# A change to a kernel

A Trainium2 kernel in raw Bass. Each change is traced through the code before it is run; then its result is given, and at the end why.

## The inputs

From the reference program:

~~~python
kernel_name = 'mk_adaln_d1_jaxref_r8_e7e124'
~~~

The reference program's inputs, by name, type and shape:

~~~text
L0_attn_hidden_states: float32 [8, 256, 128]
L0_attn_ln1_g: float32 [128]
L0_attn_ln1_b: float32 [128]
L0_attn_wq: float32 [128, 128]
L0_attn_bq: float32 [128]
L0_attn_wk: float32 [128, 128]
L0_attn_bk: float32 [128]
L0_attn_wv: float32 [128, 128]
L0_attn_bv: float32 [128]
L0_attn_wproj: float32 [128, 128]
L0_attn_bproj: float32 [128]
L0_attn_ln2_g: float32 [128]
L0_attn_ln2_b: float32 [128]
L0_attn_w1: float32 [128, 512]
L0_attn_b1: float32 [512]
L0_attn_w2: float32 [512, 128]
L0_attn_b2: float32 [128]
L0_ffn_Wg: float32 [8, 128, 128]
L0_ffn_Wu: float32 [8, 128, 128]
L0_ffn_Wd: float32 [8, 128, 128]
L0_ffn_Wr: float32 [128, 8]
L0_ffn_temperature: float32 [1]
L0_c: float32 [8, 128]
L0_wmod: float32 [128, 768]
~~~

## The kernel

This version passes the check below. Parts that the changes do not touch are left out, as marked.

~~~python
import struct
from contextlib import ExitStack
import concourse.bass as bass
from concourse import mybir
from concourse.alu_op_type import AluOpType as ALU
F32 = mybir.dt.float32
BF16 = mybir.dt.bfloat16
F32R = mybir.dt.float32r
ACT = mybir.ActivationFunctionType
AX_X = mybir.AxisListType.X
P = 128
B, S, D = 8, 256, 128
TPB = S // P
NT = B * TPB
NH, HD = 16, 8
H2 = NH // 2
WIN = 64
PAD = WIN // 4
LINE = S + 2 * PAD
TERMS = 6
DEEP = 3
ROWS = HD * TERMS
MROWS = ROWS + 2
VC = 2 * HD
FF = 4
E = 8
GT = 4
NG = NT // GT
GW = GT * P
# ... lines 30 to 39 left out
def build(nc, x, wqkvp, w1, w2, wg, wu, wd, wr, temp, c_t, wmod, cols, rows, ident, alpha, vmask,
          earlier, out):
    ctx = ExitStack()
    def sb(name, shape, dt=F32):
        return ctx.enter_context(nc.sbuf_tensor(name, shape, dt))
    def sem(name):
        return ctx.enter_context(nc.semaphore(name))
# ... lines 47 to 50 left out
    def after(s, n):
        return (max(n, 0) if isinstance(n, int) else n) + ahead_by.get(s.name, 0)
# ... lines 53 to 56 left out
    with ctx:
# ... lines 58 to 70 left out
        idf = sb("idf", [P, P])
# ... lines 72 to 91 left out
        x1t = [sb(f"x1t{i}", [P, LINE]) for i in range(2)]
# ... lines 93 to 103 stand in the diff
        ctxn = sb("ctxn", [P, 2, 2, D])
# ... lines 105 to 111 stand in the diff
        rc = [sb(f"rc{i}", [P, NT, E, E]) for i in range(2)]
        rsm = [sb(f"rsm{i}", [P, NT]) for i in range(3)]
        sg = [sb(f"sg{i}", [P, GW]) for i in range(2)]
        acc = sb("acc", [P, GT, D])
        fin = sb("fin", [P, GT, D])
        with ExitStack() as attention:
            vb = [attention.enter_context(nc.sbuf_tensor(f"vb{i}", [P, 2, NH, 2, 2, VC], F32)) for i in range(2)]
# ... lines 119 to 132 stand in the diff
        c_loaded, small_loaded, wa_loaded = sem("c_loaded"), sem("small_loaded"), sem("wa_loaded")
        late_loaded = sem("late_loaded")
        consts = sem("consts")
        consts_pool = sem("consts_pool")
        ones_ready = sem("ones_ready")
# ... lines 138 to 145 left out
        x1t_ready = sem("x1t_ready")
# ... lines 147 to 160 stand in the diff
        norm_step = sem("norm_step")
        ctx_done, ctxt_ready = sem("ctx_done"), sem("ctxt_ready")
        proj_done, att_ready = sem("proj_done"), sem("att_ready")
# ... lines 164 to 183 left out
        ahead = [att_ready, ctxt_ready, proj_done, ctx_done, norm_step, exp_done, pv_done, pvs_ready, pt_done,
# ... lines 185 to 196 left out
        block = ctx.enter_context(nc.Block())
        def group_normed(b):
            return b - (B - NG + 1) if b >= B - NG + 1 else None
        @block.sync
# ... lines 201 to 206 stand in the diff
                                      (0, 3, 1, parts[:, :, 1, :]),
# ... lines 208 to 231 stand in the diff
            sp.dma_start(wms[:], wmod.rearrange("p (c d) -> p c d", c=6)).then_inc(c_loaded, 16)
            for dst, src in ((col, cols), (row, rows.rearrange("o (r d) -> o r d", r=2).broadcast_to([P, 2, D])),
                             (idf, ident)):
                sp.dma_start(dst[:], src).then_inc(small_loaded, 16)
            sp.dma_start(xs[:, 2:NT], x_v[:, 2:NT]).then_inc(x_rest, 16)
            sp.dma_start(wa[:], wqkvp.rearrange("p (c d) -> p c d", c=4)).then_inc(wa_loaded, 16)
# ... lines 238 to 248 stand in the diff
                                 (wgs, wg.rearrange("p (e i) -> p e i", e=E)),
# ... lines 250 to 253 left out
                    sp.dma_start(dst[:], src).then_inc(late_loaded, 16)
# ... lines 255 to 265 stand in the diff
                step(b)
            out_v = out.rearrange("b (k p) d -> p (b k) d", p=P)
            with sp.Fori(0, NG) as g:
                sp.wait_ge(fin_step, after(fin_step, 2 * g + 2))
                apart(sp)
                sp.dma_start(out_v[:, ds(GT * g, GT)], fin[:]).then_inc(out_stored, 16)
            sp.wait_ge(out_stored, after(out_stored, 16 * NG))
        @block.tensor
        def _(pe):
            def keep_busy(n):
                for _ in range(n):
                    pe.matmul(psv[:, S:2 * S], ones[:, 0:P], ones[:], start=True, stop=True)
# ... lines 278 to 280 left out
            def transpose_x(b):
                pe.wait_ge(ln_dve, after(ln_dve, 14 * (b + 1)))
                for k in range(TPB):
                    m = pe.transpose(w0b[:, k * P:(k + 1) * P], x1h[:, k, :], idf[:])
                m.then_inc(xt_done, 1)
            def project_qk(b):
                n = b % 2
                pe.wait_ge(x1t_ready, after(x1t_ready, 2 * (b + 1)))
                pe.matmul(w0b[:, 0:LINE], wa[:, 0, :], x1t[n][:], start=True, stop=True)
                pe.matmul(w1b[:, 0:LINE], wa[:, 1, :], x1t[n][:], start=True, stop=True
                          ).then_inc(qk_done, 1)
            def project_v(b, eo):
                n = b % 2
                pe.wait_ge(x1v_ready, after(x1v_ready, b + 1))
                for sel in range(2):
                    j, at = 2 * eo + sel, 32 * eo + P * sel
# ... lines 297 to 361 stand in the diff
            def gather_context(b):
                pe.wait_ge(norm_step, after(norm_step, 6 * (b + 1)))
                for eo in range(2):
                    for half in range(2):
                        at = 32 * eo + WIN * half
                        dst = w1b[:, at:at + 2 * P].rearrange("p (s q) -> p s q", s=2)[:, :, 0:WIN]
# ... lines 368 to 370 left out
            def project_out(b):
                pe.wait_ge(ctxt_ready, after(ctxt_ready, b + 1))
                for k in range(TPB):
                    m = pe.matmul(w1b[:, k * P:(k + 1) * P], ctxt[:, k * P:(k + 1) * P], wa[:, 3, :],
                                  start=True, stop=True)
# ... lines 376 to 396 stand in the diff
                          ).then_inc(w1_done, 1)
            for s in ahead:
# ... lines 399 to 419 left out
            modulation(7, bk[1])
            pe.wait_ge(qk_ready, after(qk_ready, 4))
            transpose_x(1)
            project_qk(1)
            pe.wait_ge(qk_ready, after(qk_ready, 8))
# ... lines 425 to 507 stand in the diff
            def second(g, c):
                if c == 0 and g:
                    pe.wait_ge(comb_step, after(comb_step, 3 * g - 2))
                pe.wait_ge(gelu_done, after(gelu_done, FF * g + c + 1))
# ... lines 512 to 515 left out
            def turn_normed(g, bank):
                pe.wait_ge(ln3_step, after(ln3_step, 13 * (g + 1)))
                if g < 2:
                    pe.wait_ge(h2t_ready, after(h2t_ready, NG))
                for k in range(GT):
                    m = pe.transpose(bank[:, k * P:(k + 1) * P], xh2[g % 2][:, k, :], idf[:])
                m.then_inc(t3_done, 1)
# ... lines 523 to 549 left out
            for g in range(NG):
                for c in range(FF):
                    if g < NG - 1:
                        first(g + 1, c)
                    second(g, c)
                    if c == 2 and g == NG - 1:
                        router(1)
# ... lines 557 to 563 stand in the diff
            for u in range(E * NG):
# ... lines 565 to 576 left out
        def _(act):
            def copy_mod(b, bank):
                act.wait_ge(mod_done, after(mod_done, b + 1))
                act.activation(modb[:, ds(b, 1), CA, :], bank[:, 0:D], ACT.Identity, bias=1.0).then_inc(mod_ready, 1)
                act.activation(modb[:, ds(b, 1), SA:, :], bank[:, D:4 * D], ACT.Copy).then_inc(mod_ready, 1)
            def copy_xt(b):
# ... lines 583 to 588 stand in the diff
                pads = x1t[n][:].rearrange("p (a c) -> p a c", a=2)
                act.activation(pads[:, 0, 0:PAD], ends[:, 0, :], ACT.Identity, bias=col[:, LN1B:LN1B + 1],
                               scale=col[:, LN1G:LN1G + 1])
                act.activation(pads[:, 1, LINE // 2 - PAD:], ends[:, 1, :], ACT.Identity,
                               bias=col[:, LN1B:LN1B + 1], scale=col[:, LN1G:LN1G + 1]).then_inc(x1t_ready, 1)
# ... lines 594 to 601 stand in the diff
                               ).then_inc(qk_ready, 1)
                act.activation(qk[:, 1, :], w1b[:, 0:LINE], ACT.Identity, bias=col[:, BK:BK + 1]
                               ).then_inc(qk_ready, 1)
                act.activation(parts[:, 0, 1, :], w1b[:, 0:LINE], ACT.Identity, bias=col[:, BK:BK + 1]
                               ).then_inc(qk_ready, 1)
            def copy_v(b):
                n = b % 2
                act.wait_ge(v_done, after(v_done, 2 * (b + 1)))
                act.wait_ge(pv_done, after(pv_done, 4 * (b - 1)))
                for eo in range(2):
                    for half in range(2):
                        p = slice(WIN * half, WIN * half + WIN)
# ... lines 614 to 629 stand in the diff
                act.activation(ctxt[:], w1b[:, PAD:PAD + S], ACT.Identity, bias=col[:, BV:BV + 1]
                               ).then_inc(ctxt_ready, 1)
            def copy_pv(b, eo):
                act.wait_ge(pv_done, after(pv_done, 4 * b + 2 * eo + 2))
                act.wait_ge(pt_done, after(pt_done, 2 * b + eo))
# ... lines 635 to 641 stand in the diff
            copy_mod(0, bk[0])
            copy_mod(1, bk[1])
            act.wait_ge(modt_done, after(modt_done, 1))
            act.activation(modt[:, 0, :], w0b[:, 0:B], ACT.Copy).then_inc(modt_ready, 1)
            act.activation(modt[:, 1, :], w0b[:, B:2 * B], ACT.Identity, bias=1.0).then_inc(modt_ready, 1)
# ... lines 647 to 651 left out
            copy_xt(0)
            copy_qk(0)
            copy_mod(5, bk[5])
            copy_mod(6, bk[0])
            copy_xt(1)
# ... lines 657 to 698 stand in the diff
            def copy_h3t(g, bank):
                act.wait_ge(t3_done, after(t3_done, g + 1))
                for j in range(2):
                    b = 2 * g + j
                    for dst in (h3t[:, S * b:S * (b + 1)], h3part[:, S * b:S * (b + 1)]):
                        act.activation(dst, bank[:, S * j:S * (j + 1)], ACT.Identity, bias=modt[:, 0, b:b + 1],
                                       scale=modt[:, 1, b:b + 1]).then_inc(h3t_ready, 1)
# ... lines 706 to 709 left out
            def silu(u, e):
                act.wait_ge(gate_done, after(gate_done, u + 1))
                act.wait_ge(hh_ready, after(hh_ready, u - 1))
                act.activation(sg[e % 2][:], bk[e % 2][:], ACT.Silu).then_inc(silu_done, 1)
            for g in range(NG):
                for c in range(FF):
                    act.wait_ge(w1_done, after(w1_done, FF * g + c + 1))
                    act.wait_ge(w2_done, after(w2_done, FF * (g - 1) + c + 1))
                    act.activation(gt[:, c, :], bk[2 + c][:], ACT.Gelu, bias=col[:, B1 + c:B1 + c + 1]
                                   ).then_inc(gelu_done, 1)
                    if g == 0 and c == 3:
                        act.wait_ge(late_loaded, after(late_loaded, 128))
                        weight_part(0)
# ... lines 723 to 733 stand in the diff
                for dst, factor in ((2, -1.0 / 0.1), (3, -1.0 / 0.3)) if j else ((1, -1.0),):
                    act.activation(rt[dst][:, tiles], rt[0][:, tiles], ACT.Exp, scale=factor).then_inc(rt_exp, 1)
# ... lines 736 to 753 left out
        def _(pool):
# ... lines 755 to 758 left out
            def first_root_x(b):
                pool.wait_ge(ln_dve, after(ln_dve, 14 * b + 5))
                root(rs[:, 0:TPB], ve[:, 0:TPB], TPB, ln_pool)
            def norm_x(b):
# ... lines 763 to 772 left out
            def second_root_x(b):
                pool.wait_ge(ln_dve, after(ln_dve, 14 * b + 12))
                root(rs[:, 0:TPB], ve[:, 0:TPB], TPB, ln_pool)
            def root_tokens(g):
                pool.wait_ge(ln2_step, after(ln2_step, 9 * (g + 1)))
                root(rs[:, 0:GT], ve[:, 0:GT], GT, ln2_root)
            def copy_x1v(b):
                n = b % 2
                pool.wait_ge(x1t_ready, after(x1t_ready, 2 * (b + 1)))
# ... lines 782 to 788 stand in the diff
                pool.tensor_copy(high, src).then_inc(mp_step, 1)
                pool.wait_ge(mp_step, after(mp_step, 4 * b + 2 * hf + 1))
                pool.tensor_tensor(low, src, high, ALU.subtract).then_inc(mp_step, 1)
# ... lines 792 to 795 left out
            pool.memset(vb[0][:], 0.0).then_inc(consts_pool, 1)
            pool.memset(vb[1][:], 0.0).then_inc(consts_pool, 1)
# ... lines 798 to 803 left out
            norm_x(1)
            second_root_x(1)
            copy_x1v(0)
            first_root_x(2)
# ... lines 808 to 834 stand in the diff
                pool.wait_ge(h3t_ready, after(h3t_ready, 4 * (g + 1)))
                tokens = slice(GW * g, GW * (g + 1))
# ... lines 837 to 871 left out
        def _(dve):
# ... lines 873 to 882 left out
            def ln_a(b):
                stats(lambda k: xs[:, ds(TPB * b + k, 1), :], ln_dve, 14 * b, TPB, st, mv, ve[:, 0:TPB])
            def ln_b(b):
                dve.wait_ge(ln_pool, after(ln_pool, 5 * b + 1))
                for k in range(TPB):
                    standard(xh[:, k, :], xs[:, ds(TPB * b + k, 1), :], mv[:, k, 0:1], rs[:, k:k + 1]
                             ).then_inc(ln_dve, 1)
            def ln_c(b):
                dve.wait_ge(ln_dve, after(ln_dve, 14 * b + 7))
                dve.wait_ge(ln_pool, after(ln_pool, 5 * b + 3))
                stats(lambda k: h1[:, k, :], ln_dve, 14 * b + 7, TPB, st, mv, ve[:, 0:TPB])
            def ln_d(b):
                dve.wait_ge(ln_pool, after(ln_pool, 5 * b + 5))
                dve.wait_ge(xt_done, after(xt_done, b))
                for k in range(TPB):
                    standard(x1h[:, k, :], h1[:, k, :], mv[:, k, 0:1], rs[:, k:k + 1]).then_inc(ln_dve, 1)
            def spread_sc(b0, n):
                dve.tensor_copy(scb[:, b0:b0 + n, :],
# ... lines 901 to 906 stand in the diff
                else:
                    dve.wait_ge(parts_step, after(parts_step, 3 * b + 1))
# ... lines 909 to 923 stand in the diff
                sums = pst[:].rearrange("p (h f v) -> p h f v", h=NH, v=VC)
                dve.wait_ge(norm_step, after(norm_step, base))
                dve.reciprocal(rsum[:], sums[:, :, :, HD]).then_inc(norm_step, 1)
                dve.wait_ge(norm_step, after(norm_step, base + 1))
                dve.tensor_tensor(fac[:], rsum[:], alph[:, eo:eo + 1, :].broadcast_to([P, NH, 2]), ALU.mult
                                  ).then_inc(norm_step, 1)
                dve.wait_ge(norm_step, after(norm_step, base + 2))
                dve.wait_ge(ctx_done, after(ctx_done, b))
                dst = ctxn[:, eo, :, :].rearrange("p f (h d) -> p h f d", d=HD)
# ... lines 933 to 941 left out
            def ln2_stats(g):
                dve.wait_ge(att_ready, after(att_ready, 2 * (g + 1)))
                stats(lambda k: res[:, GT * g + k, :], ln2_step, 9 * g, GT, st, mv, ve[:, 0:GT])
# ... lines 945 to 964 left out
# ... lines 965 to 971 stand in the diff
# ... lines 972 to 1000 left out
            ln_a(2)
            ln_b(2)
            cut_qk(1, 0)
            cut_qk(1, 1)
# ... lines 1005 to 1059 stand in the diff
            gate(GB)
            def combine(g):
                dve.wait_ge(w2_done, after(w2_done, FF * (g + 1)))
# ... lines 1063 to 1093 left out
            def route(part, step):
                t0, t1 = ROUTED[part]
# ... lines 1096 to 1166 left out
            def accumulate(g, e, beside=range(0)):
# ... lines 1168 to 1172 left out
                for k in range(GT):
                    src, w = bk[4 + e % 2][:, k * P:(k + 1) * P], rt[2][:, ds(GT * g + k, 1), e]
# ... lines 1175 to 1214 left out
def downs_after(u):
    first = E * (NG - 1)
# ... lines 1217 to 1221 left out
ROUTED = ((0, NT // 2), (NT // 2, NT))
# ... lines 1223 to 1236 left out
    for sel in range(2):
        for eo in range(2):
# ... lines 1239 to 1271 left out
~~~

## The check

Each version is built for the chip and then run in the instruction-level simulator with its race detector on. The run must end, and the outputs must be finite and agree with the reference within bounds. A version can fail by a data race, a semaphore race, a deadlock, NaN or inf, wrong values, a read of memory that it has not written, or a refusal by the build. The simulator fills memory that was never written with NaN and refuses most reads of bytes that still belong to an earlier tile.

## Change 1, to the kernel above

~~~diff
--- before.py
+++ after.py
@@ -93,11 +93,10 @@
         x1v = [sb(f"x1v{i}", [P, LINE]) for i in range(2)]
         qk = sb("qk", [P, 2, LINE])
         qkr = sb("qkr", [P, 2, LINE])
-        parts = sb("parts", [P, 3, 2, LINE], BF16)
         nm = sb("nm", [P, 8, H2])
         mp = sb("mp", [P, 2, 2, 2, H2], BF16)
-        mt = sb("mt", [4 * H2, S], BF16)
-        prob = [sb(f"prob{i}", [P, H2, 2, WIN]) for i in range(2)]
+        mt = [sb(f"mt{i}", [4 * H2, S], BF16) for i in range(2)]
+        prob = sb("prob", [P, 2, H2, 2, WIN])
         pvs = sb("pvs", [P, 4, P])
         rsum = sb("rsum", [P, NH, 2])
         fac = sb("fac", [P, NH, 2])
@@ -105,7 +104,6 @@
         ctxt = sb("ctxt", [P, S])
         xh2 = [sb(f"xh2{i}", [P, GT, D]) for i in range(2)]
         h2t = sb("h2t", [P, NT * P])
-        gt = sb("gt", [P, FF, GW])
         resb = sb("resb", [P, GT, D])
         comb = sb("comb", [P, GT, D])
         rt = [sb(f"rt{i}", [P, NT, E]) for i in range(5)]
@@ -119,14 +117,18 @@
             qst = [[attention.enter_context(nc.sbuf_tensor(f"qst{i}{eo}", [P, H2, LINE], BF16)) for eo in range(2)]
                    for i in range(DEEP)]
             kst = [attention.enter_context(nc.sbuf_tensor(f"kst{i}", [P, H2, LINE], BF16)) for i in range(DEEP)]
+            parts_of = [attention.enter_context(nc.sbuf_tensor(f"parts{i}", [P, 3, 2, LINE], BF16)) for i in range(2)]
+        gt = sb("gt", [P, FF, GW])
         wpart = sb("wpart", [P, 2, E, P], F32R)
         wrest = sb("wrest", [P, 2, E, P], F32R)
         h3part = sb("h3part", [P, NT * P], F32R)
         h3rest = sb("h3rest", [P, NT * P], F32R)
         h3t = sb("h3t", [P, NT * P])
         hh = [sb(f"hh{i}", [P, GW]) for i in range(E)]
-        bk = [ctx.enter_context(nc.psum_tensor(f"bank{i}", [P, 512], F32)) for i in range(8)]
-        psa, psb, (psv, pst), (w0b, w1b) = bk[0:2], bk[2:4], bk[4:6], bk[6:8]
+        psa, psb = [ctx.enter_context(nc.psum_tensor(f"pair{i}", [P, 2, 512], F32)) for i in range(2)]
+        bk = [pair[:, i, :] for pair in (psa, psb) for i in range(2)]
+        bk += [ctx.enter_context(nc.psum_tensor(f"bank{i}", [P, 512], F32)) for i in range(4, 8)]
+        (psv, pst), (w0b, w1b) = bk[4:6], bk[6:8]
         scr = nc.dram_tensor("stack_scratch", [B, 2, TERMS, P, LINE], BF16, kind="Internal").ap()
         waits_met = sem("waits_met")
         x_first, x_rest = sem("x_first"), sem("x_rest")
@@ -147,14 +149,13 @@
         x1v_ready = sem("x1v_ready")
         qk_done, qk_ready = sem("qk_done"), sem("qk_ready")
         parts_step = sem("parts_step")
-        q_written, k_written = sem("q_written"), sem("k_written")
-        stack_ready = sem("stack_ready")
-        odd_ready = sem("odd_ready")
+        q_written, k_written = [[sem(f"{k}_written{i}") for i in range(2)] for k in "qk"]
+        stack_ready = [sem(f"stack_ready{i}") for i in range(DEEP)]
         v_done, v_ready = sem("v_done"), sem("v_ready")
         a_done, max_done = sem("a_done"), sem("max_done")
         mp_step = sem("mp_step")
         mt_done, mt_ready = sem("mt_done"), sem("mt_ready")
-        mrow_ready = sem("mrow_ready")
+        mrow_ready = [sem(f"mrow_ready{i}") for i in range(2)]
         b_done, exp_done = sem("b_done"), sem("exp_done")
         pv_done = sem("pv_done")
         pvs_ready, pt_done = sem("pvs_ready"), sem("pt_done")
@@ -201,6 +202,7 @@
         def _(sp):
             def write_parts(b):
                 sp.wait_ge(parts_step, after(parts_step, 3 * (b + 1)))
+                parts = parts_of[b % 2]
                 for t0, n, k, src in ((0, 3, 0, parts[:, 0:1, 0, :].broadcast_to([P, 3, LINE])),
                                       (3, 2, 0, parts[:, 1:2, 0, :].broadcast_to([P, 2, LINE])),
                                       (5, 1, 0, parts[:, 2:3, 0, :]),
@@ -208,24 +210,25 @@
                                       (3, 2, 1, parts[:, 0:2, 1, :]),
                                       (5, 1, 1, parts[:, 0:1, 1, :])):
                     dst = scr[b, k].rearrange("t p n -> p t n")
-                    sp.dma_start(dst[:, t0:t0 + n, :], src).then_inc((q_written, k_written)[k], 16)
+                    sp.dma_start(dst[:, t0:t0 + n, :], src).then_inc((q_written, k_written)[k][b % 2], 16)
             def read_stacks(b):
                 n = b % DEEP
                 if b >= DEEP:
                     sp.wait_ge(b_done, after(b_done, 8 * (b - DEEP + 1)))
-                for k, stack, written in ((0, qst[n][0], q_written), (1, kst[n], k_written)):
-                    sp.wait_ge(written, after(written, 48 * (b + 1)))
+                for k, stack, written in ((0, qst[n][0], q_written), (1, kst[n], k_written),
+                                          (0, qst[n][1], q_written)):
+                    sp.wait_ge(written[b % 2], after(written[b % 2], 48 * (b // 2 + 1)))
                     rows_of = scr[b, k].rearrange("t (d h) n -> (t d) h n", h=NH)
                     for r in range(2):
                         sp.dma_start(stack[64 * r:64 * r + ROWS], rows_of[:, H2 * r:H2 * r + H2, :]
-                                     ).then_inc(stack_ready, 16)
+                                     ).then_inc(stack_ready[n], 16)
             def write_mrow(b, hf):
                 sp.wait_ge(mt_ready, after(mt_ready, 2 * b + hf + 1))
                 for par in range(2):
                     for part in range(2):
                         r, at = 64 * par + ROWS + part, 16 * part + 8 * par
-                        sp.dma_start(qst[b % DEEP][hf][r:r + 1, :, 32 * hf:32 * hf + S], mt[at:at + 8, :]
-                                     ).then_inc(mrow_ready, 16)
+                        sp.dma_start(qst[b % DEEP][hf][r:r + 1, :, 32 * hf:32 * hf + S], mt[hf][at:at + 8, :]
+                                     ).then_inc(mrow_ready[hf], 16)
             x_v = x.rearrange("p (t d) -> p t d", t=NT)
             sp.dma_start(xs[:, 0:2], x_v[:, 0:2]).then_inc(x_first, 16)
             sp.dma_start(cts[:], c_t).then_inc(c_loaded, 16)
@@ -238,11 +241,12 @@
             for dst, src in ((alph, alpha), (vmsk, vmask)):
                 sp.dma_start(dst[:], src).then_inc(small_loaded, 16)
             write_parts(0)
-            sp.wait_ge(ones_ready, after(ones_ready, 3 * DEEP))
+            sp.wait_ge(ones_ready, after(ones_ready, 2 * DEEP))
             read_stacks(0)
             write_parts(1)
+            read_stacks(1)
             write_mrow(0, 0)
-            read_stacks(1)
+            write_parts(2)
             def load_late():
                 for dst, src in ((w1s, w1.rearrange("p (c d) -> p c d", c=FF)),
                                  (w2s, w2.rearrange("p (c d) -> p c d", c=FF)),
@@ -255,11 +259,11 @@
             def step(b):
                 write_mrow(b, 1)
                 if b + 2 < B:
-                    write_parts(b + 2)
+                    read_stacks(b + 2)
                 if b + 1 < B:
                     write_mrow(b + 1, 0)
-                if b + 2 < B:
-                    read_stacks(b + 2)
+                if b + 3 < B:
+                    write_parts(b + 3)
                 if b == B - 2:
                     load_late()
             for b in range(B):
@@ -297,65 +301,61 @@
                     m = pe.matmul(w0b[:, j * P:(j + 1) * P], x1v[n][:, at:at + P], wa[:, 2, :],
                                   start=True, stop=True)
                 m.then_inc(v_done, 1)
-            def spans(g):
-                eo, par, sel = g // 4, g // 2 % 2, g % 2
-                return par, [(half, 32 * (4 * sel + 2 * half + eo)) for half in range(2)]
-            def scores_a(b, g):
-                if g == 0:
-                    pe.wait_ge(stack_ready, after(stack_ready, 64 * (b + 1)))
-                    pe.wait_ge(mt_ready, after(mt_ready, 2 * b))
-                else:
-                    pe.wait_ge(max_done, after(max_done, 8 * b + g - 1))
-                if g == 4:
-                    pe.wait_ge(odd_ready, after(odd_ready, 2 * (b + 1)))
-                par, halves = spans(g)
-                eo, n = g // 4, b % DEEP
-                rows_ = slice(64 * par, 64 * par + ROWS)
+            def spans(eo, sel):
+                return [(half, 32 * (4 * sel + 2 * half + eo)) for half in range(2)]
+            def scores_a(b, pair):
+                if pair == 0:
+                    pe.wait_ge(stack_ready[b % DEEP], after(stack_ready[b % DEEP], 96 * (b // DEEP + 1)))
+                pe.wait_ge(max_done, after(max_done, 4 * b + pair))
+                eo, sel, n = pair // 2, pair % 2, b % DEEP
                 for h2 in range(H2):
-                    for half, at in halves:
-                        m = pe.matmul(psa[g % 2][WIN * half:WIN * half + WIN, WIN * h2:WIN * h2 + WIN],
-                                      qst[n][eo][rows_, h2, at:at + WIN], kst[n][rows_, h2, at:at + WIN],
-                                      start=True, stop=True)
-                m.then_inc(a_done, 1)
-            def scores_b(b, g):
-                if g % 4 == 0:
-                    pe.wait_ge(mrow_ready, after(mrow_ready, 128 * b + 64 * (g // 4 + 1)))
-                if g:
-                    pe.wait_ge(exp_done, after(exp_done, 8 * b + g - 1))
-                par, halves = spans(g)
-                bank, eo, n = psb[g % 2], g // 4, b % DEEP
-                rows_ = slice(64 * par, 64 * par + MROWS)
+                    for half, at in spans(eo, sel):
+                        for par in range(2):
+                            rows_ = slice(64 * par, 64 * par + ROWS)
+                            m = pe.matmul(psa[WIN * half:WIN * half + WIN, par, WIN * h2:WIN * h2 + WIN],
+                                          qst[n][eo][rows_, h2, at:at + WIN], kst[n][rows_, h2, at:at + WIN],
+                                          start=True, stop=True)
+                            if h2 == H2 - 1 and half == 1:
+                                m.then_inc(a_done, 1)
+            def scores_b(b, pair):
+                eo, sel, n = pair // 2, pair % 2, b % DEEP
+                if sel == 0:
+                    pe.wait_ge(mrow_ready[eo], after(mrow_ready[eo], 64 * (b + 1)))
+                pe.wait_ge(exp_done, after(exp_done, 4 * b + pair))
                 for h2 in range(H2):
-                    for half, at in halves:
-                        m = pe.matmul(bank[WIN * half:WIN * half + WIN, WIN * h2:WIN * h2 + WIN],
-                                      kst[n][rows_, h2, at:at + WIN], qst[n][eo][rows_, h2, at:at + WIN],
-                                      start=True, stop=True)
-                m.then_inc(b_done, 1)
-            def transpose_m(b, hf, bank):
+                    for half, at in spans(eo, sel):
+                        for par in range(2):
+                            rows_ = slice(64 * par, 64 * par + MROWS)
+                            m = pe.matmul(psb[WIN * half:WIN * half + WIN, par, WIN * h2:WIN * h2 + WIN],
+                                          kst[n][rows_, h2, at:at + WIN], qst[n][eo][rows_, h2, at:at + WIN],
+                                          start=True, stop=True)
+                            if h2 == H2 - 1 and half == 1:
+                                m.then_inc(b_done, 1)
+            def transpose_m(b, hf):
                 pe.wait_ge(mp_step, after(mp_step, 4 * b + 2 * hf + 2))
+                pe.wait_ge(norm_step, after(norm_step, 3 * (2 * b + hf - 2)))
                 for sel in range(2):
-                    m = pe.transpose(bank[0:32, 64 * sel:64 * sel + 64].bitcast(BF16),
+                    m = pe.transpose(pst[0:32, 64 * sel:64 * sel + 64].bitcast(BF16),
                                      mp[:, sel].rearrange("p c a h -> p (c a h)"), idb[:])
                 m.then_inc(mt_done, 1)
-            def probs_v(b, gp):
-                n = b % 2
-                pe.wait_ge(exp_done, after(exp_done, 8 * b + 2 * gp + 2))
-                if gp == 0:
+            def probs_v(b, pair):
+                eo, sel, n = pair // 2, pair % 2, b % 2
+                pe.wait_ge(exp_done, after(exp_done, 4 * b + pair + 1))
+                if pair == 0:
                     pe.wait_ge(v_ready, after(v_ready, 4 * (b + 1)))
-                eo, par = gp // 2, gp % 2
-                if par == 0:
+                if sel == 0:
                     pe.wait_ge(pvs_ready, after(pvs_ready, 2 * b + eo))
-                for hg in range(2):
-                    for sel in range(2):
+                for par in range(2):
+                    for hg in range(2):
                         for ct in range(4):
                             h2, at = 4 * hg + ct, S * par + P * hg + WIN * sel
                             m = pe.matmul(psv[32 * ct:32 * ct + 32, at:at + WIN],
-                                          vb[n][:, eo, H2 * par + h2, sel, :, :], prob[par][:, h2, sel, :],
+                                          vb[n][:, eo, H2 * par + h2, sel, :, :], prob[:, par, h2, sel, :],
                                           start=True, stop=True)
                 m.then_inc(pv_done, 1)
             def turn_sums(b, eo):
                 pe.wait_ge(pvs_ready, after(pvs_ready, 2 * b + eo + 1))
-                pe.wait_ge(norm_step, after(norm_step, 3 * (2 * b + eo)))
+                pe.wait_ge(mt_ready, after(mt_ready, min(2 * b + eo + 3, 2 * B)))
                 for k in range(4):
                     m = pe.transpose(pst[:, k * P:(k + 1) * P], pvs[:, k, :], idf[:])
                 m.then_inc(pt_done, 1)
@@ -376,21 +376,19 @@
                 m.then_inc(proj_done, 1)
             def turn_tokens(g):
                 pe.wait_ge(xh2_ready, after(xh2_ready, g + 1))
-                if g == 0:
-                    pe.wait_ge(mt_ready, after(mt_ready, 2 * B))
-                elif g == 1:
-                    pe.wait_ge(max_done, after(max_done, 8 * B))
+                if g < 2:
+                    pe.wait_ge(max_done, after(max_done, 4 * B))
                 else:
                     pe.wait_ge(h2t_ready, after(h2t_ready, g - 1))
                 for k in range(GT):
-                    m = pe.transpose(psa[g % 2][:, k * P:(k + 1) * P], xh2[g % 2][:, k, :], idf[:])
+                    m = pe.transpose(bk[g % 2][:, k * P:(k + 1) * P], xh2[g % 2][:, k, :], idf[:])
                 m.then_inc(t2_done, 1)
             def first(g, c):
                 pe.wait_ge(h2t_ready, after(h2t_ready, g + 1))
                 if g:
                     pe.wait_ge(gelu_done, after(gelu_done, FF * (g - 1) + c + 1))
                 elif c < 2:
-                    pe.wait_ge(exp_done, after(exp_done, 8 * B))
+                    pe.wait_ge(exp_done, after(exp_done, 4 * B))
                 elif c == 2:
                     pe.wait_ge(norm_step, after(norm_step, 6 * B))
                 pe.matmul(bk[2 + c][:], w1s[:, c, :], h2t[:, GW * g:GW * (g + 1)], start=True, stop=True
@@ -425,83 +423,70 @@
             project_v(0, 0)
             project_v(0, 1)
             pe.wait_ge(mod_ready, after(mod_ready, 2 * B))
-            for g in range(5):
-                scores_a(0, g)
-            transpose_m(0, 0, w1b)
+            for pair in range(2):
+                scores_a(0, pair)
             pe.wait_ge(v_ready, after(v_ready, 4))
             transpose_x(2)
-            for g in range(5, 8):
-                scores_a(0, g)
-            keep_busy(6)
-            scores_b(0, 0)
-            scores_b(0, 1)
-            pe.wait_ge(mt_ready, after(mt_ready, 1))
+            scores_a(0, 2)
             project_qk(2)
-            def step(b):
-                ahead, prep = b + 1 < B, b + 3 < B
-                def a(g):
+            transpose_m(0, 0)
+            scores_a(0, 3)
+            keep_busy(8)
+            pe.wait_ge(qk_ready, after(qk_ready, 12))
+            transpose_x(3)
+            def half_step(b, eo):
+                ahead, prep, later = b + 1 < B, b + 3 < B, b + 4 < B
+                if eo == 0:
+                    transpose_m(b, 1)
+                elif ahead:
+                    transpose_m(b + 1, 0)
+                scores_b(b, 2 * eo)
+                if ahead:
+                    scores_a(b + 1, 2 * eo)
+                if eo == 0:
+                    if prep:
+                        pe.wait_ge(att_ready, after(att_ready, b - 1))
+                        project_qk(b + 3)
+                    if not ahead:
+                        turn_tokens(0)
+                    if b:
+                        turn_sums(b - 1, 1)
+                else:
                     if ahead:
-                        scores_a(b + 1, g)
-                scores_b(b, 2)
-                pe.wait_ge(max_done, after(max_done, 8 * (b + 1)))
-                transpose_m(b, 1, psa[0])
-                probs_v(b, 0)
-                scores_b(b, 3)
-                a(0)
-                if b + 2 < B:
-                    pe.wait_ge(qk_ready, after(qk_ready, 4 * (b + 3)))
-                if b:
-                    gather_context(b - 1)
+                        if prep:
+                            pe.wait_ge(qk_ready, after(qk_ready, 4 * (b + 4)))
+                        project_v(b + 1, 0)
+                        project_v(b + 1, 1)
+                    if b:
+                        project_out(b - 1)
+                    if not ahead:
+                        turn_tokens(1)
+                    turn_sums(b, 0)
+                if b or eo:
+                    keep_busy(3)
+                probs_v(b, 2 * eo)
+                scores_b(b, 2 * eo + 1)
                 if ahead:
-                    project_v(b + 1, 0)
-                    project_v(b + 1, 1)
-                else:
-                    turn_tokens(0)
-                a(1)
-                probs_v(b, 1)
-                if b:
-                    project_out(b - 1)
-                scores_b(b, 4)
-                a(2)
-                scores_b(b, 5)
-                a(3)
-                turn_sums(b, 0)
-                if ahead:
-                    keep_busy(3)
-                if prep:
+                    scores_a(b + 1, 2 * eo + 1)
+                if eo == 0:
+                    if b:
+                        if prep:
+                            pe.wait_ge(qk_ready, after(qk_ready, 4 * (b + 4)))
+                        gather_context(b - 1)
+                elif later:
                     pe.wait_ge(v_ready, after(v_ready, 4 * (b + 2)))
-                    transpose_x(b + 3)
-                a(4)
-                pe.wait_ge(att_ready, after(att_ready, b))
-                if ahead:
-                    transpose_m(b + 1, 0, w1b)
-                else:
-                    turn_tokens(1)
-                probs_v(b, 2)
-                scores_b(b, 6)
-                a(5)
-                if prep:
-                    pe.wait_ge(mt_ready, after(mt_ready, 2 * b + 3))
-                    project_qk(b + 3)
-                scores_b(b, 7)
-                a(6)
-                if not ahead:
+                    transpose_x(b + 4)
+                elif not ahead:
                     turn_tokens(2)
-                probs_v(b, 3)
-                if ahead:
-                    scores_b(b + 1, 0)
-                else:
-                    pe.wait_ge(late_loaded, after(late_loaded, 128))
-                    first(0, 0)
-                a(7)
-                turn_sums(b, 1)
-                if ahead:
-                    keep_busy(3)
-                    scores_b(b + 1, 1)
-                else:
-                    first(0, 1)
+                probs_v(b, 2 * eo + 1)
             for b in range(B):
-                step(b)
+                for eo in range(2):
+                    half_step(b, eo)
+            pe.wait_ge(late_loaded, after(late_loaded, 128))
+            first(0, 0)
+            turn_sums(B - 1, 1)
+            first(0, 1)
+            pe.wait_ge(att_ready, after(att_ready, B - 1))
             gather_context(B - 1)
             first(0, 2)
             project_out(B - 1)
@@ -557,7 +542,7 @@
                 if g == 0:
                     turn_tokens(NG - 1)
                 elif g < NG - 1:
-                    turn_normed(g - 1, psa[g - 1])
+                    turn_normed(g - 1, bk[g - 1])
                 if g == 2:
                     router(0)
             pe.wait_ge(wrest_ready, after(wrest_ready, PIECES))
@@ -583,6 +568,7 @@
                 n = b % 2
                 act.wait_ge(xt_done, after(xt_done, b + 1))
                 act.wait_ge(qk_done, after(qk_done, b - 1))
+                act.wait_ge(x1v_ready, after(x1v_ready, b - 1))
                 act.activation(x1t[n][:, PAD:PAD + S], w0b[:, 0:S], ACT.Identity, bias=col[:, LN1B:LN1B + 1],
                                scale=col[:, LN1G:LN1G + 1]).then_inc(x1t_ready, 1)
                 ends = w0b[:, 0:2 * (S - PAD)].rearrange("p (a c) -> p a c", a=2)[:, :, 0:PAD]
@@ -594,8 +580,9 @@
             def copy_qk(b):
                 act.wait_ge(qk_done, after(qk_done, b + 1))
                 act.wait_ge(parts_step, after(parts_step, 3 * b))
-                act.wait_ge(q_written, after(q_written, 48 * b))
-                act.wait_ge(k_written, after(k_written, 48 * b))
+                for written in (q_written[b % 2], k_written[b % 2]):
+                    act.wait_ge(written, after(written, 48 * (b // 2)))
+                parts = parts_of[b % 2]
                 act.activation(qk[:, 0, :], w0b[:, 0:LINE], ACT.Identity, bias=bqs[:], scale=SCALE
                                ).then_inc(qk_ready, 1)
                 act.activation(parts[:, 0, 0, :], w0b[:, 0:LINE], ACT.Identity, bias=bqs[:], scale=SCALE
@@ -614,16 +601,11 @@
                         src = w0b[p, 2 * P * eo:2 * P * (eo + 1)].rearrange("p (s h d) -> p s h d", s=2, d=HD)
                         dst = vb[n][p, eo, :, :, half, 0:HD].rearrange("p h s d -> p s h d")
                         act.activation(dst, src, ACT.Copy).then_inc(v_ready, 1)
-            def exp(b, g):
-                act.wait_ge(b_done, after(b_done, 8 * b + g + 1))
-                act.wait_ge(pv_done, after(pv_done, 4 * b + g // 2 - 1))
-                act.activation(prob[g // 2 % 2][:, :, g % 2, :], psb[g % 2][:].rearrange("p (h q) -> p h q", h=H2),
+            def exp(b, pair):
+                act.wait_ge(b_done, after(b_done, 8 * b + 2 * pair + 2))
+                act.wait_ge(pv_done, after(pv_done, 4 * b + pair - 1))
+                act.activation(prob[:, :, :, pair % 2, :], psb[:].rearrange("p a (h q) -> p a h q", h=H2),
                                ACT.Exp).then_inc(exp_done, 1)
-            def copy_odd(b, half):
-                act.wait_ge(stack_ready, after(stack_ready, 64 * (b + 1)))
-                heads = slice(H2 // 2 * half, H2 // 2 * (half + 1))
-                even, odd = [qst[b % DEEP][eo][0:64 + ROWS, heads, LINE - S:LINE] for eo in range(2)]
-                act.activation(odd, even, ACT.Copy).then_inc(odd_ready, 1)
             def copy_ctxt(b):
                 act.wait_ge(ctx_done, after(ctx_done, b + 1))
                 act.wait_ge(proj_done, after(proj_done, b))
@@ -635,7 +617,7 @@
                 act.activation(pvs[:], psv[:].rearrange("p (k q) -> p k q", q=P), ACT.Copy).then_inc(pvs_ready, 1)
             def copy_h2t(g):
                 act.wait_ge(t2_done, after(t2_done, g + 1))
-                act.activation(h2t[:, GW * g:GW * (g + 1)], psa[g % 2][:], ACT.Identity,
+                act.activation(h2t[:, GW * g:GW * (g + 1)], bk[g % 2][:], ACT.Identity,
                                bias=col[:, LN2B:LN2B + 1], scale=col[:, LN2G:LN2G + 1]).then_inc(h2t_ready, 1)
             act.wait_ge(c_loaded, after(c_loaded, 32))
             act.activation(sce[:, 0, :], cts[:], ACT.Exp, scale=-1.0).then_inc(sc_exp, 1)
@@ -657,42 +639,31 @@
             copy_qk(1)
             copy_mod(7, bk[1])
             copy_v(0)
-            copy_odd(0, 0)
-            copy_odd(0, 1)
             copy_xt(2)
-            exp(0, 0)
-            exp(0, 1)
             copy_qk(2)
+            copy_xt(3)
             def step(b):
-                ahead, prep = b + 1 < B, b + 3 < B
-                exp(b, 2)
+                ahead, prep, later = b + 1 < B, b + 3 < B, b + 4 < B
+                exp(b, 0)
+                if prep:
+                    copy_qk(b + 3)
+                if not ahead:
+                    copy_h2t(0)
+                exp(b, 1)
                 if b:
                     copy_ctxt(b - 1)
-                exp(b, 3)
-                if not ahead:
-                    copy_h2t(0)
                 copy_pv(b, 0)
-                if ahead:
-                    copy_odd(b + 1, 0)
-                exp(b, 4)
+                exp(b, 2)
                 if ahead:
                     copy_v(b + 1)
-                    copy_odd(b + 1, 1)
-                exp(b, 5)
-                if prep:
-                    copy_xt(b + 3)
-                if not ahead:
+                else:
                     copy_h2t(1)
-                exp(b, 6)
-                exp(b, 7)
-                copy_pv(b, 1)
+                exp(b, 3)
+                if later:
+                    copy_xt(b + 4)
                 if not ahead:
                     copy_h2t(2)
-                else:
-                    exp(b + 1, 0)
-                    exp(b + 1, 1)
-                if prep:
-                    copy_qk(b + 3)
+                copy_pv(b, 1)
             for b in range(B):
                 step(b)
             copy_ctxt(B - 1)
@@ -723,11 +694,11 @@
                     if g == 1 and c > 0:
                         weight_part(c)
                     if g == 3 and c == 3:
-                        copy_h3t(1, psa[1])
+                        copy_h3t(1, bk[1])
                     if g == 1 and c == 1:
                         copy_h2t(NG - 1)
                 if g == 2:
-                    copy_h3t(0, psa[0])
+                    copy_h3t(0, bk[0])
             def routing_exps(part, j):
                 tiles = slice(*ROUTED[part])
                 act.wait_ge(rt_step, after(rt_step, RT_ALL * part + (RT_DIST if j else 1)))
@@ -782,7 +753,7 @@
                 pool.wait_ge(v_done, after(v_done, 2 * (b - 1)))
                 pool.tensor_copy(x1v[n][:, PAD:PAD + S], x1t[n][:, PAD:PAD + S]).then_inc(x1v_ready, 1)
             def cut_m(b, hf):
-                pool.wait_ge(max_done, after(max_done, 8 * b + 4 * hf + 4))
+                pool.wait_ge(max_done, after(max_done, 4 * b + 2 * hf + 2))
                 pool.wait_ge(mt_done, after(mt_done, 2 * b + hf))
                 src = nm[:, 4 * hf:4 * hf + 4, :].rearrange("p (a s) h -> p s a h", a=2)
                 high, low = mp[:, :, 0], mp[:, :, 1]
@@ -808,27 +779,29 @@
             norm_x(2)
             second_root_x(2)
             copy_x1v(1)
-            cut_m(0, 0)
             first_root_x(3)
             norm_x(3)
+            cut_m(0, 0)
+            second_root_x(3)
             cut_m(0, 1)
-            second_root_x(3)
-            copy_x1v(2)
+            first_root_x(4)
+            norm_x(4)
             def step(b):
                 group = group_normed(b)
+                if b + 2 < B:
+                    copy_x1v(b + 2)
                 if b + 4 < B:
-                    first_root_x(b + 4)
+                    second_root_x(b + 4)
+                if group is not None:
+                    root_tokens(group)
                 if b + 1 < B:
                     cut_m(b + 1, 0)
-                if group is not None:
-                    root_tokens(group)
-                if b + 4 < B:
-                    norm_x(b + 4)
-                    second_root_x(b + 4)
+                if b + 5 < B:
+                    first_root_x(b + 5)
                 if b + 1 < B:
                     cut_m(b + 1, 1)
-                if b + 3 < B:
-                    copy_x1v(b + 3)
+                if b + 5 < B:
+                    norm_x(b + 5)
             for b in range(B):
                 step(b)
             def token_rest(g):
@@ -901,6 +874,7 @@
                                 sce[:, 3, b0:b0 + n].rearrange("p (b o) -> p b o", o=1).broadcast_to([P, n, P])
                                 ).then_inc(scb_ready, 1)
             def cut_qk(b, half):
+                parts = parts_of[b % 2]
                 if half == 0:
                     dve.wait_ge(qk_ready, after(qk_ready, 4 * (b + 1)))
                     dve.tensor_tensor(qkr[:], qk[:], parts[:, 0], ALU.subtract).then_inc(parts_step, 1)
@@ -909,15 +883,17 @@
                     dve.tensor_copy(parts[:, 1], qkr[:]).then_inc(parts_step, 1)
                     dve.wait_ge(parts_step, after(parts_step, 3 * b + 2))
                     dve.tensor_tensor(parts[:, 2], qkr[:], parts[:, 1], ALU.subtract).then_inc(parts_step, 1)
-            def maxima(b, g):
-                dve.wait_ge(a_done, after(a_done, 8 * b + g + 1))
-                dve.wait_ge(mp_step, after(mp_step, 4 * (b - 1) + 2 * (g // 4) + 2))
-                dve.tensor_reduce(nm[:, g, :], psa[g % 2][:].rearrange("p (h k) -> p h k", h=H2), AX_X, ALU.max,
+            def maxima(b, pair):
+                dve.wait_ge(a_done, after(a_done, 8 * b + 2 * pair + 2))
+                eo, sel = pair // 2, pair % 2
+                dve.wait_ge(mp_step, after(mp_step, 4 * (b - 1) + 2 * eo + 2))
+                groups = nm[:, 4 * eo:4 * eo + 4, :].rearrange("p (a s) h -> p a s h", a=2)[:, :, sel, :]
+                dve.tensor_reduce(groups, psa[:].rearrange("p a (h k) -> p a h k", h=H2), AX_X, ALU.max,
                                   negate=True).then_inc(max_done, 1)
             def copy_mt(b, hf):
                 dve.wait_ge(mt_done, after(mt_done, 2 * b + hf + 1))
-                dve.wait_ge(mrow_ready, after(mrow_ready, 64 * (2 * b + hf)))
-                dve.tensor_copy(mt[:], (psa[0] if hf else w1b)[0:32, 0:128].bitcast(BF16)).then_inc(mt_ready, 1)
+                dve.wait_ge(mrow_ready[hf], after(mrow_ready[hf], 64 * b))
+                dve.tensor_copy(mt[hf][:], pst[0:32, 0:128].bitcast(BF16)).then_inc(mt_ready, 1)
             def normalise(b, eo):
                 dve.wait_ge(pt_done, after(pt_done, 2 * b + eo + 1))
                 base = 6 * b + 3 * eo
@@ -965,7 +941,6 @@
             for n in range(DEEP):
                 for par in range(2):
                     dve.memset(kst[n][64 * par + 32:64 * par + 64].bitcast(F32), TWO_ONES).then_inc(ones_ready, 1)
-                dve.memset(qst[n][0][32:64].bitcast(F32), 0.0).then_inc(ones_ready, 1)
             dve.wait_ge(sc_exp, after(sc_exp, 1))
             dve.tensor_scalar(sce[:, 1, :], sce[:, 0, :], 1.0, None, ALU.add).then_inc(sc_step, 1)
             dve.wait_ge(sc_step, after(sc_step, 1))
@@ -1005,55 +980,56 @@
             ln_c(2)
             ln_d(2)
             ln_a(3)
-            for g in range(5):
-                maxima(0, g)
+            maxima(0, 0)
+            ln_b(3)
+            maxima(0, 1)
+            ln_c(3)
+            maxima(0, 2)
             copy_mt(0, 0)
-            ln_b(3)
-            for g in range(5, 8):
-                maxima(0, g)
-            ln_c(3)
+            ln_d(3)
+            maxima(0, 3)
+            ln_a(4)
             cut_qk(2, 0)
             cut_qk(2, 1)
-            ln_d(3)
+            ln_b(4)
             def step(b):
-                ahead, prep, norm, group = b + 1 < B, b + 3 < B, b + 4 < B, group_normed(b)
-                def maxima_next(g):
-                    if ahead:
-                        maxima(b + 1, g)
+                ahead, prep, group = b + 1 < B, b + 3 < B, group_normed(b)
                 copy_mt(b, 1)
-                maxima_next(0)
-                maxima_next(1)
+                if ahead:
+                    maxima(b + 1, 0)
+                if b:
+                    normalise(b - 1, 1)
+                if b + 4 < B:
+                    ln_c(b + 4)
+                if ahead:
+                    maxima(b + 1, 1)
+                if b + 4 < B:
+                    ln_d(b + 4)
+                if group is not None:
+                    ln2_stats(group)
+                if prep:
+                    cut_qk(b + 3, 0)
+                if ahead:
+                    copy_mt(b + 1, 0)
+                    maxima(b + 1, 2)
+                normalise(b, 0)
+                if prep:
+                    cut_qk(b + 3, 1)
                 if b:
                     attention_out(b - 1)
-                if norm:
-                    ln_a(b + 4)
-                if group is not None:
-                    ln2_stats(group)
-                maxima_next(2)
-                if norm:
-                    ln_b(b + 4)
-                maxima_next(3)
-                normalise(b, 0)
-                if ahead:
-                    copy_mt(b + 1, 0)
-                maxima_next(4)
                 if group is not None:
                     normed_tokens(group)
-                maxima_next(5)
-                if not ahead:
+                if b + 5 < B:
+                    ln_a(b + 5)
+                if ahead:
+                    maxima(b + 1, 3)
+                else:
                     gate(GA)
-                if norm:
-                    ln_c(b + 4)
-                maxima_next(6)
-                maxima_next(7)
-                normalise(b, 1)
-                if norm:
-                    ln_d(b + 4)
-                if prep:
-                    cut_qk(b + 3, 0)
-                    cut_qk(b + 3, 1)
+                if b + 5 < B:
+                    ln_b(b + 5)
             for b in range(B):
                 step(b)
+            normalise(B - 1, 1)
             attention_out(B - 1)
             ln2_stats(NG - 1)
             normed_tokens(NG - 1)
~~~

### Trace

1. Hunks in order.
- `parts` leaves the base and `mt` becomes two. `prob` becomes one [P,2,H2,2,WIN] tile. `gt` moves behind the `attention` stack, where `parts_of` (2) joins.
- `psa`, `psb` become two-bank tensors (banks 0-1, 2-3), and `bk` holds views.
- `q_written`, `k_written` split by parity, `stack_ready` by `b % DEEP`, `mrow_ready` by half. `odd_ready` goes.
- SP reads the odd Q stack by DMA and changes its order.
- PE works in pairs (both `par` at once). `transpose_m` goes to `pst`. The loop becomes `half_step`.
- ACT: `exp` per pair, no `copy_odd`, a new wait on `x1v_ready`. Pool and DVE orders change, `maxima` is per pair, and the `qst` memset goes.

2. Space. Base: -3456 (`parts`) -8192 (`gt`) +512 (`mt`); `prob` stays 8192. Attention stack: vb 16384 + qst 27648 + kst 13824 + parts 6912 = 64768. Overlay: gt 8192 + wpart 8192 + wrest 8192 + three h3 tiles 24576 + hh 16384 = 65536. The old peak was 57856, so the net is -11136 + 7680 = -3456 bytes. It fits.

3. Does `gt` overwrite live `vb[0]`? The first Gelu waits `w1_done` >= 1 from `first(0, 0)`, which stands on PE after `probs_v(7, 3)`. Matmuls complete in program order, as the Trainium skill's TensorE page states. `weight_part(0)` comes later still, behind `w1_done` 4. Closed.

4. Unwritten rows. The removed memset covered qst rows 48-63, which only `copy_odd` read in full. `scores_a` reads 48 rows. `scores_b` reads 50: rows 48 and 49 come from `write_mrow`, columns 32*hf to 32*hf+256. Spans for eo=0 start at 0, 64, 128, 192; for eo=1 at 32, 96, 160, 224, ending at 288 = LINE. All are written. The kst ones are two memsets per buffer, which matches `2 * DEEP`.

5. DMA counts. A stack set is 3 stacks x 2 halves x 16 = 96, as `96 * (b // DEEP + 1)` says. Q and K writes are 3 x 16 = 48 each. Can `write_parts(b + 3)` fill a wait meant for b+1? SP passed `read_stacks(b + 1)` a step earlier, and ACT's wait for parity (b+3) stands before the copy that lets those DMAs issue. `mrow_ready[hf]` gains 64 per b; `copy_mt(b, hf)` waits 64*b before the next set can be issued. No mixed increments.

6. Pair geometry. `psa[..., par, 64*h2..]` puts row tile 0 in bank 0 and row tile 64 in bank 1. The PSUM page forbids two row tiles in one bank at once; here each keeps its own. Increments: two per pair, 8 per b, against `8 * b + 2 * pair + 2`. The `nm` index is 4eo+2a+sel, the old g. `scores_a` waits `max_done` 4b+pair, all earlier maxima. Each matmul stays in one bank, and `maxima` has three free dims over two banks, which the errata page lets one instruction read.

7. Probabilities. `exp` writes [par, h, sel=pair%2, q]. `probs_v` reads `prob[:, par, h2, sel, :]` after `exp_done` 4b+pair+1. Reuse of a sel plane waits `pv_done` 4b+pair-1, exactly the pair two back. psv columns 256par+128hg+64sel cover 0-511 over the two pairs. `keep_busy(3)` writes psv columns 256-511: in each half step it follows `turn_sums`, which waited for `pvs_ready`, so the old sums are copied.

8. `pst` shared by transposed maxima and sums. PE order for b=1: `transpose_m(1,1)`, `turn_sums(0,1)`, `transpose_m(2,0)`, `turn_sums(1,0)`. `transpose_m(1,1)` waits norm_step 3*(2+1-2)=3, which is `normalise(0,0)`. `turn_sums(0,1)` waits mt_ready 0+1+3=4, which is `copy_mt(1,1)`. `transpose_m(2,0)` waits 6, and `turn_sums(1,0)` waits mt_ready 5. All match.

9. The ends of that chain. At b=0 no `turn_sums` separates `transpose_m(0,0)` from (0,1). The latter waits mp_step 4, hence max_done 4, hence `maxima(0,3)`, which DVE runs after `copy_mt(0,0)`; the PSUM page calls the VectorE queue strict FIFO. `transpose_m(1,0)` likewise needs `maxima(1,1)` after `copy_mt(0,1)`. At b=7 no `transpose_m` guards `turn_sums(7,0)`, yet `gather_context(6)` already waited norm_step 42. For `turn_sums(7,1)`, `turn_tokens(2)` waited `xh2_ready` 3, and `normed_tokens(2)` stands on DVE after `normalise(7,0)`. Its increment line is left out, so this link is inferred from its name and place.

10. `w0b` and `w1b`. `project_qk(b+3)` waits att_ready b-1 (w1b free of `project_out(b-2)`) and x1t_ready (w0b free of transpose b+3). `project_v(b+1)` waits qk_ready 4(b+4). At b=5 and later that wait is gone: `probs_v(b, 0)` has waited v_ready 4(b+1), so w0b is copied. For w1b at b=5, `gather_context(4)` waits norm_step 30 from `normalise(4,1)`, later on DVE than `attention_out(3)`. Covered by queue order. Before the last gather there is an explicit att_ready 7.

11. x1t and x1v. `copy_xt(b)` reuses x1t[b%2]; x1v_ready b-1 means `copy_x1v(b-2)` is over, the needed reader on Pool. qk_done b-1 covers the PE reader. The prologue has `copy_xt(3)` needing x1v_ready 2, given by `copy_x1v(1)` before Pool's step loop.

12. Cycle hunt, middle trip b=2. `scores_b(2,0)` needs mrow[0] 192 from SP step(1), whose wait is mt_ready 5 from `transpose_m(2,0)` in half_step(1,1). `scores_a(3,0)` needs stack 3, read in SP step(1) after b_done 8. `transpose_m(2,1)` needs `maxima(2,3)`, from `scores_a(2,3)` at the end of half_step(1,1). mrow[1] for `scores_b(2,2)` sits behind SP's `write_parts(4)`, needing `cut_qk(4,1)` in DVE step(1), fed by `project_qk(4)` in half_step(1,0). DVE `normalise(1,1)` needs `turn_sums(1,1)`, behind `copy_mt(2,1)` just done. Pool's `second_root_x(6)` needs `ln_c(6)`, which precedes `maxima(3,1)` and so `cut_m(3,0)`. `first_root_x(7)` needs `ln_a(7)`, before `maxima(3,3)`. No loop closes.

13. Last trip. `turn_tokens(0)` needs xh2_ready 1 from DVE step(5). `turn_tokens(1)` has its copy after `exp(7,2)`, and it precedes no wait on that copy. `turn_tokens(2)` writes bk[0] after h2t_ready 1, copied after `exp(7,0)`. `ln2_stats(2)` needs att_ready 6, from `attention_out(5)` in step(6). `first(0,0)` needs exp_done 32, given by `exp(7,3)` before `copy_h2t(2)`. `normalise(7,1)` now follows the loop, after `turn_sums(7,1)`. Free of cycles.

14. Prologue. PE `project_qk(2)` stands before `transpose_m(0,0)` and depends on `copy_xt(2)`, needing only `copy_x1v(0)`. DVE `ln_d(3)` needs xt_done 3, from `transpose_x(2)`, and `second_root_x(3)`, after `cut_m(0,0)` with max_done 2. `ln_b(4)` needs `first_root_x(4)`, after `cut_m(0,1)`, fed by the earlier `maxima(0,3)`. It drains.

15. Weighing. No fault follows from the printed lines. The riskiest access is the shared `pst`, closed by `norm_step, 3 * (2 * b + hf - 2)` and `mt_ready, min(2 * b + eo + 3, 2 * B)`, plus in-order DVE work at both ends. What risk remains is a race at the places that lean on DVE queue order. The forecast is a pass.

Verdict before the run: it passes the check (chance of passing: 80 in 100).

### Result

The version passed the check. It also gave the right result on a Trainium2 chip.

## Why change 1 passed

A near version failed with a semaphore race:

~~~text
SemaphoreRace: SP (I-108) increments semaphore 136:mrow_ready from 64 to 80 and is not ordered after PE (I-545)'s wait for it >= 64, which can be met by SP (I-96) (incremented it to 16), SP (I-97) (incremented it to 32), SP (I-98) (incremented it to 48), SP (I-99) (incremented it to 64) and also by SP (I-97) (incremented it to 32), SP (I-98) (incremented it to 48), SP (I-99) (incremented it to 64) and this update: on hardware the wait may pass after either.
~~~

From that version to this one (the hunks that bear on the fault; 6 others are left out):

~~~diff
--- before.py
+++ after.py
@@ -150,11 +150,11 @@
         qk_done, qk_ready = sem("qk_done"), sem("qk_ready")
         parts_step = sem("parts_step")
-        q_written, k_written = sem("q_written"), sem("k_written")
-        stack_ready = sem("stack_ready")
+        q_written, k_written = [[sem(f"{k}_written{i}") for i in range(2)] for k in "qk"]
+        stack_ready = [sem(f"stack_ready{i}") for i in range(DEEP)]
         v_done, v_ready = sem("v_done"), sem("v_ready")
         a_done, max_done = sem("a_done"), sem("max_done")
         mp_step = sem("mp_step")
         mt_done, mt_ready = sem("mt_done"), sem("mt_ready")
-        mrow_ready = sem("mrow_ready")
+        mrow_ready = [sem(f"mrow_ready{i}") for i in range(2)]
         b_done, exp_done = sem("b_done"), sem("exp_done")
         pv_done = sem("pv_done")
@@ -229,5 +229,5 @@
                         r, at = 64 * par + ROWS + part, 16 * part + 8 * par
                         sp.dma_start(qst[b % DEEP][hf][r:r + 1, :, 32 * hf:32 * hf + S], mt[hf][at:at + 8, :]
-                                     ).then_inc(mrow_ready, 16)
+                                     ).then_inc(mrow_ready[hf], 16)
             x_v = x.rearrange("p (t d) -> p t d", t=NT)
             sp.dma_start(xs[:, 0:2], x_v[:, 0:2]).then_inc(x_first, 16)
@@ -321,5 +321,5 @@
                 eo, sel, n = pair // 2, pair % 2, b % DEEP
                 if sel == 0:
-                    pe.wait_ge(mrow_ready, after(mrow_ready, 64 * (2 * b + eo + 1)))
+                    pe.wait_ge(mrow_ready[eo], after(mrow_ready[eo], 64 * (b + 1)))
                 pe.wait_ge(exp_done, after(exp_done, 4 * b + pair))
                 for h2 in range(H2):
@@ -893,5 +893,5 @@
             def copy_mt(b, hf):
                 dve.wait_ge(mt_done, after(mt_done, 2 * b + hf + 1))
-                dve.wait_ge(mrow_ready, after(mrow_ready, 64 * (2 * b + hf - 1)))
+                dve.wait_ge(mrow_ready[hf], after(mrow_ready[hf], 64 * b))
                 dve.tensor_copy(mt[hf][:], pst[0:32, 0:128].bitcast(BF16)).then_inc(mt_ready, 1)
             def normalise(b, eo):
~~~

The weakest place is `mrow_ready`, because `half_step(0, 0)` issues `transpose_m(b, 1)` before `scores_b(b, 0)`. `write_mrow(0, 1)` itself waits only for `mt_ready` 2, and `write_parts(2)` before it on SP only for `parts_step` 9, so its DMAs may run while PE still waits for the row DMAs of half 0.

In the near version both halves increment one semaphore, and PE waits for 64. The message shows that wait met either by 16, 32, 48, 64, or by three of those updates plus I-108. I-108 is likely the first DMA of `write_mrow(0, 1)`, and PE's I-545 is likely the wait of `scores_b(0, 0)`. The rule is the message's; the Trainium skill's DMA page agrees that DMAs in flight on one semaphore can fill each other's count.

`.then_inc(mrow_ready[hf], 16)` and the wait on `mrow_ready[eo]` for `64 * (b + 1)` separate the halves. Within one semaphore, the next set needs `transpose_m(b + 1, hf)`, which PE issues after its wait in `scores_b(b, 2 * hf)`. For half 0 that is `half_step(b, 1)` after `half_step(b, 0)`; for half 1 it is `half_step(b + 1, 0)` after `half_step(b, 1)`. DVE's wait for `64 * b` is met before it copies the next set's `mt[hf]`.

Before change 1 one semaphore sufficed: `scores_b(0, 0)` preceded `transpose_m(0, 1)`, and `copy_mt` waited for `64 * (2 * b + hf)`.

The trace in hindsight. The forecast was right. Step 5 decided the matter: DVE's wait for `64 * b` on `mrow_ready[hf]` orders each set after the increments of the sets before it, which also closes PE's wait, the one the near version raced on.
Step 13 is false in "it precedes no wait on that copy": `turn_tokens(NG - 1)` and `first(1, c)` both wait for `h2t_ready` 2, which `copy_h2t(1)` gives.
Step 14 is false in "needing only copy_x1v(0)": `copy_xt(2)` also waits for `xt_done` 3 and `qk_done` 1.
Neither hides a cycle. Step 9's link through `xh2_ready` rested on a left-out increment; the pass shows no race found there.

To carry over. When a reorder lets a second set of DMAs start before the consumer has waited for the first, check for each wait that the next increments of that same semaphore depend on something issued after the wait or on all the increments that the wait counts; otherwise add a wait that gives that order, or give the sets separate semaphores.
